# Layer-norm epilogue rebuilt: early centring of t, variance by matmul with ones, gamma per partition, new split of work between engines

A Trainium2 kernel in raw Bass, reviewed for correctness before it was run.

## The reference

~~~python
import numpy as np
import jax
import jax.numpy as jnp
def _softmax(x, axis=-1):
    return jax.nn.softmax(x, axis=axis)
def _gelu(x):
    return jax.nn.gelu(x, approximate=True)
def _silu(x):
    return jax.nn.silu(x)
def _sigmoid(x):
    return jax.nn.sigmoid(x)
def _layernorm(x, axis=-1, eps=1e-05):
    m = jnp.mean(x, axis=axis, keepdims=True)
    v = jnp.var(x, axis=axis, keepdims=True)
    return (x - m) / jnp.sqrt(v + eps)
def _scatter_add(tgt, idx, src, axis=0):
    return tgt.at[idx].add(src)
def _segment_sum(src, seg, n):
    return jax.ops.segment_sum(src, seg, n)
kernel_name = 'mk_adj_preln_d1_adj_r2_351932'
def setup_inputs(seed: int=0):
    np.random.seed(seed)
    _w = jnp.asarray
    def _rec_inputs():
        import jax
        import jax.numpy as jnp
        _gk = jax.random.key(seed)
        x = 0.0001732 + 1 * jax.random.normal(jax.random.fold_in(_gk, 1), (5120, 64), jnp.float32)
        _w = (1.0 + jnp.arange(5120, dtype=jnp.float32)) ** (-0.5)
        _w = _w / _w.mean()
        _pij = jnp.clip(0.00078125 * _w[:, None] * _w[None, :], 0.0, 1.0)
        _a = jax.random.uniform(jax.random.fold_in(_gk, 2), (5120, 5120)) < _pij
        _af = _a.astype(jnp.float32)
        _af = _af * jax.random.uniform(jax.random.fold_in(_gk, 3), (5120, 5120), jnp.float32, 0.05, 0.02)
        adj = _af
        return (x, adj)
    x, adj = _rec_inputs()
    def _L0_gnn_setup():
        import jax, jax.numpy as jnp
        import numpy as np
        N_USERS = 2048
        N_ITEMS = 3072
        EMB = 64
        LN_EPS = 1e-05
        key = jax.random.key(seed)
        ks = jax.random.split(key, 10)
        N = N_USERS + N_ITEMS
        ego = jax.random.normal(ks[0], (N, EMB), jnp.float32)
        adj = (jax.random.uniform(ks[1], (N, N), jnp.float32) < 0.01).astype(jnp.float32) * 0.02
        xav = float(np.sqrt(6.0 / (EMB + EMB)))
        W_u = jax.random.uniform(ks[2], (EMB, EMB), jnp.float32, -xav, xav)
        W_i = jax.random.uniform(ks[3], (EMB, EMB), jnp.float32, -xav, xav)
        diag_u = jax.random.uniform(ks[4], (N_USERS,), jnp.float32, 0.99, 1.01)
        diag_i = jax.random.uniform(ks[5], (N_ITEMS,), jnp.float32, 0.99, 1.01)
        par_u = jax.random.uniform(ks[6], (2,), jnp.float32, 0.0, 0.99)
        par_i = jax.random.uniform(ks[7], (2,), jnp.float32, 0.0, 0.99)
        ln_gamma = jnp.ones((EMB,), jnp.float32)
        ln_beta = jnp.zeros((EMB,), jnp.float32)
        return {'ego_embeddings': ego, 'adj': adj, 'W_u': W_u, 'diag_u': diag_u, 'par_u': par_u, 'W_i': W_i, 'diag_i': diag_i, 'par_i': par_i, 'ln_gamma': ln_gamma, 'ln_beta': ln_beta}
    _L0_gnn_all = _L0_gnn_setup()
    _L0_gnn_in = {k: v for k, v in _L0_gnn_all.items() if k in ('W_u', 'diag_u', 'par_u', 'W_i', 'diag_i', 'par_i', 'ln_gamma', 'ln_beta')}
    del _L0_gnn_all
    return {'x': x, 'adj': adj, 'L0_gnn_W_u': _L0_gnn_in['W_u'], 'L0_gnn_diag_u': _L0_gnn_in['diag_u'], 'L0_gnn_par_u': _L0_gnn_in['par_u'], 'L0_gnn_W_i': _L0_gnn_in['W_i'], 'L0_gnn_diag_i': _L0_gnn_in['diag_i'], 'L0_gnn_par_i': _L0_gnn_in['par_i'], 'L0_gnn_ln_gamma': _L0_gnn_in['ln_gamma'], 'L0_gnn_ln_beta': _L0_gnn_in['ln_beta']}
def reference(x, adj, L0_gnn_W_u, L0_gnn_diag_u, L0_gnn_par_u, L0_gnn_W_i, L0_gnn_diag_i, L0_gnn_par_i, L0_gnn_ln_gamma, L0_gnn_ln_beta):
    import jax
    import jax.numpy as jnp
    def _L0_gnn_ref(ego_embeddings, adj, W_u, diag_u, par_u, W_i, diag_i, par_i, ln_gamma, ln_beta):
        import jax, jax.numpy as jnp
        import numpy as np
        N_USERS = 2048
        N_ITEMS = 3072
        EMB = 64
        LN_EPS = 1e-05
        nu = diag_u.shape[0]
        res = ego_embeddings
        ego_u = ego_embeddings[:nu]
        ego_i = ego_embeddings[nu:]
        u = par_u[0] * par_u[1] * (diag_u[:, None] * ego_u @ W_u) + ego_u
        i = par_i[0] * par_i[1] * (diag_i[:, None] * ego_i @ W_i) + ego_i
        e = jnp.concatenate([u, i], axis=0)
        h = adj @ (adj.T @ e)
        mu = jnp.mean(h, axis=-1, keepdims=True)
        var = jnp.var(h, axis=-1, keepdims=True)
        out = (h - mu) * jax.lax.rsqrt(var + LN_EPS) * ln_gamma + ln_beta + res
        return out
    h = jnp.maximum(_layernorm(x, axis=-1), 0.0)
    x = x + _L0_gnn_ref(h, adj, L0_gnn_W_u, L0_gnn_diag_u, L0_gnn_par_u, L0_gnn_W_i, L0_gnn_diag_i, L0_gnn_par_i, L0_gnn_ln_gamma, L0_gnn_ln_beta)
    return x
_drawn_inputs = setup_inputs
def setup_inputs(seed=0):
    import zlib
    import numpy as np
    out = dict(_drawn_inputs(seed))
    spreads = {'L0_gnn_ln_gamma': (1.0, 0.2), 'L0_gnn_ln_beta': (0.0, 0.1)}
    factors = {'L0_gnn_diag_u': 8.0, 'L0_gnn_W_i': 2.924, 'L0_gnn_diag_i': 8.0}
    for name, (base, spread) in spreads.items():
        noise = np.random.default_rng([zlib.crc32(name.encode()), seed]).standard_normal(out[name].shape)
        drawn = base * np.exp(spread * noise) if base else spread * noise
        out[name] = jnp.asarray(drawn.astype(out[name].dtype))
    for name, factor in factors.items():
        out[name] = (out[name] * factor).astype(out[name].dtype)
    return out
~~~

## The kernel before

This version passed the check below.

~~~python
import itertools
from contextlib import ExitStack
import concourse.bass as bass
from concourse import mybir
P = 128
N = 5120
D = 64
N_USERS = 2048
Q = 32
QUADRANTS = P // Q
ROWS = 1024
GROUPS = N // ROWS
GT = ROWS // P
HALF = GT // 2
WIDE = 256
PANELS = N // WIDE
LAST = PANELS - 1
BLOCKS = WIDE // P
STRIPS = WIDE // Q
TURNED = GROUPS - 1
LOADED = GROUPS - 1
TILES = N // P
USER_GROUPS = N_USERS // ROWS
BANK = 512
GAMMA = TILES + 4
SMALL = GAMMA + 2 * D + 2 * P
UNITS = ((0, 4), (4, 8), (8, 16), (16, 24), (24, 32), (32, 40))
LATER = len(UNITS)
WARM = 4
LN_EPS = 1e-5
F32 = mybir.dt.float32
ALU = mybir.AluOpType
ACT = mybir.ActivationFunctionType
AX = mybir.AxisListType
def gnn_layer(nc, x, small, adj_rows, adj_cols, out):
    ctx = ExitStack()
    with ctx:
        def sb(name, shape):
            return ctx.enter_context(nc.sbuf_tensor(name, shape, F32))
        def ps(name, shape):
            return ctx.enter_context(nc.psum_tensor(name, shape, F32))
        def sem(name):
            return ctx.enter_context(nc.semaphore(name))
        natural = sb("natural", [P, 2, GROUPS, GT, WIDE])
        strips = sb("strips", [P, 2, STRIPS, TURNED, GT, Q])
        cols = sb("cols", [P, 2, 2, BLOCKS, BANK])
        xs = sb("xs", [P, TILES, D])
        e = sb("e", [P, TILES, D])
        ident = sb("ident", [P, P])
        centre = sb("centre", [P, P])
        smalls = sb("smalls", [P, SMALL])
        diag_s = smalls[:, 0:TILES]
        par = smalls[:, TILES:TILES + 4].rearrange("p (n v) -> p n v", n=2)
        gamma_s = smalls[:, GAMMA:GAMMA + D]
        beta_s = smalls[:, GAMMA + D:GAMMA + 2 * D]
        wdiag = smalls[:, GAMMA + 2 * D:SMALL].rearrange("p (n c) -> p n c", n=2)
        eps = sb("eps", [P, 1])
        idle = sb("idle", [P, 1])
        centred = sb("centred", [P, HALF, GT, D])
        squares = sb("squares", [P, 2, GT, D])
        scaled = sb("scaled", [P, 2, GT, D])
        h_in = strips[:, 1].rearrange("p c m t i -> p (c m t i)")[:, 0:TILES * D].rearrange("p (t d) -> p t d", d=D)
        total = sb("total", [P, 2, GT])
        var = sb("var", [P, 2, GT])
        rstd = sb("rstd", [P, 2, GT])
        rstd_diag = sb("rstd_diag", [P, 2, GT])
        across = sb("across", [P, 2, BANK])
        h_across = natural[:, 0, 0].rearrange("p t c -> p (t c)").rearrange("p (m k q i) -> p m k q i", m=TURNED,
                                                                            k=HALF, q=QUADRANTS)
        t_high = sb("t_high", [D, WIDE])
        t_sum = sb("t_sum", [D, WIDE])
        t = centred.rearrange("p a (b u) d -> p a b u d", b=BLOCKS)
        h_acc = ps("h_acc", [P, GROUPS, BANK])
        t_acc = ps("t_acc", [P, 2, BANK])
        s_x = [sem(f"s_x{u}") for u in range(LATER)]
        s_small = sem("s_small")
        s_natural = [[sem(f"s_natural{a}{m}") for m in range(GROUPS)] for a in range(2)]
        s_cols = [sem(f"s_cols{a}") for a in range(2)]
        s_eps = sem("s_eps")
        s_idle = sem("s_idle")
        s_zero = sem("s_zero")
        s_ident = sem("s_ident")
        s_centre_part = sem("s_centre_part")
        s_centre = sem("s_centre")
        s_scale = sem("s_scale")
        s_total = sem("s_total")
        s_centred = sem("s_centred")
        s_squares = sem("s_squares")
        s_var = sem("s_var")
        s_std = sem("s_std")
        s_rstd = sem("s_rstd")
        s_rstd_diag = sem("s_rstd_diag")
        s_h = sem("s_h")
        s_turned = sem("s_turned")
        s_positive = sem("s_positive")
        s_dhw = sem("s_dhw")
        s_e_part = sem("s_e_part")
        s_e = sem("s_e")
        s_res_part = sem("s_res_part")
        s_res = sem("s_res")
        s_first = sem("s_first")
        s_strips = sem("s_strips")
        s_t_high = sem("s_t_high")
        s_t_sum = sem("s_t_sum")
        s_t_part = sem("s_t_part")
        s_t = sem("s_t")
        s_loaded_done = sem("s_loaded_done")
        s_strips_done = sem("s_strips_done")
        s_strips_last = sem("s_strips_last")
        s_o_low = sem("s_o_low")
        s_o_high = sem("s_o_high")
        s_o_loaded = sem("s_o_loaded")
        s_o_centred = sem("s_o_centred")
        s_o_gamma = sem("s_o_gamma")
        s_o_scaled = sem("s_o_scaled")
        s_o_added = sem("s_o_added")
        s_o_done = sem("s_o_done")
        s_out = sem("s_out")
        def middle_steps(eng, step):
            with eng.Fori(1, PANELS // 2 - 1) as i:
                step(2 * i, 0, i)
                step(2 * i + 1, 1, i)
            step(LAST - 1, 0, LAST // 2)
        def firsts(g, m):
            return GROUPS * g + m + 1
        def firsts_0(g, m):
            if g == 0:
                return (1, 3, 5, 6, 7)[m]
            return (2, 4, 8, 9, 10)[m]
        def out_bank(m):
            return (t_acc[:, 0], t_acc[:, 1], h_acc[:, 0], h_acc[:, 1], h_acc[:, 2])[m]
        def strips_across(half, q):
            return (h_across[:, 2 * half:2 * half + 2, :, q:q + 2].rearrange("p m k q i -> p q (m k) i"),
                    h_acc[:, q:q + 2, 2 * P * half:2 * P * (half + 1)].rearrange("p q (k i) -> p q k i", i=Q))
        def rows_of(m):
            return slice(GT * m, GT * (m + 1))
        def unit(u):
            return slice(*UNITS[u])
        def of(buffer, u):
            lo, hi = UNITS[u]
            return buffer[:, u % 2, 0:hi - lo]
        def unit_bank(u):
            lo, hi = UNITS[u]
            return h_acc[:, u % GROUPS, 0:(hi - lo) * D]
        def centred_of(u):
            lo, hi = UNITS[u]
            at = lo // GT % HALF
            return centred[:, at, lo % GT:lo % GT + hi - lo]
        def by_tile(v):
            return v.unsqueeze(2).to_broadcast([P, v.shape[1], D])
        block = ctx.enter_context(nc.Block())
        @block.sync
        def _(sp):
            def load_x(u):
                sp.dma_start(xs[:, unit(u), :], x[:, unit(u), :]).then_inc(s_x[u], 16)
            def load_natural(g, m):
                sp.dma_start(natural[:, g % 2, m].rearrange("p t c -> p (t c)"),
                             adj_rows[g, m]).then_inc(s_natural[g % 2][m], 16)
            def load_cols(g):
                sp.dma_start(cols[:, g % 2].rearrange("p s b c -> p (s b c)"),
                             adj_cols[g]).then_inc(s_cols[g % 2], 16)
            load_x(0)
            sp.dma_start(smalls[:], small).then_inc(s_small, 16)
            load_natural(0, 0)
            load_x(3)
            load_natural(1, 0)
            load_x(4)
            load_x(5)
            for m in (1, 2):
                for g in range(2):
                    load_natural(g, m)
            for g in range(2):
                for m in (3, 4):
                    load_natural(g, m)
            load_cols(0)
            for g in range(2, PANELS):
                for m in range(GROUPS):
                    sp.wait_ge(s_first, firsts_0(g - 2, m) if g < 4 else firsts(g - 2, m))
                    if m < TURNED:
                        sp.wait_ge(s_strips, TURNED * (g - 2) + m + 1)
                    load_natural(g, m)
                if g == 2:
                    load_cols(1)
                sp.wait_ge(s_loaded_done, g - 1)
                load_cols(g)
            for m in range(GROUPS):
                if m < LOADED:
                    sp.wait_ge(s_o_added, m + 1)
                else:
                    sp.wait_ge(s_o_done, 1)
                sp.dma_start(out[:, rows_of(m), :], xs[:, rows_of(m), :]).then_inc(s_out, 16)
            sp.wait_ge(s_out, 16 * GROUPS)
        @block.gpsimd
        def _(pool):
            nc.gpsimd.memset(eps[:], LN_EPS).then_inc(s_eps, 1)
            nc.gpsimd.memset(scaled[:, 0], 0.0).then_inc(s_idle, 1)
            nc.gpsimd.memset(ident[:], 0.0).then_inc(s_zero, 1)
            pool.wait_ge(s_zero, 1)
            nc.gpsimd.affine_select(out=ident[:], in_=ident[:], compare_op=ALU.not_equal, fill=1.0, base=0,
                                    pattern=[[-1, P]], channel_multiplier=1).then_inc(s_ident, 1)
            nc.gpsimd.memset(centre[:], 0.0).then_inc(s_zero, 1)
            pool.wait_ge(s_small, 16)
            for n, (lo, hi) in enumerate(((0, N_USERS // P), (N_USERS // P, TILES))):
                nc.gpsimd.tensor_scalar(diag_s[:, lo:hi], diag_s[:, lo:hi], par[:, n, 0:1], par[:, n, 1:2],
                                        ALU.mult, ALU.mult).then_inc(s_scale, 1)
            for m in range(GROUPS):
                pool.wait_ge(s_e, LATER)
                nc.gpsimd.tensor_tensor(xs[:, rows_of(m), :], xs[:, rows_of(m), :], h_in[:, rows_of(m), :],
                                        ALU.add).then_inc(s_res_part, 1)
            for m in range(GROUPS):
                pool.wait_ge(s_res_part, m + 1)
                nc.gpsimd.tensor_tensor(xs[:, rows_of(m), :], xs[:, rows_of(m), :],
                                        beta_s.unsqueeze(1).to_broadcast([P, GT, D]),
                                        ALU.add).then_inc(s_res, 1)
            pool.wait_ge(s_zero, 2)
            pool.wait_ge(s_res, GROUPS)
            for d in range(2):
                half = slice(D * d, D * (d + 1))
                nc.gpsimd.memset(centre[half, half], -1.0 / D).then_inc(s_centre_part, 1)
            pool.wait_ge(s_centre_part, 2)
            nc.gpsimd.affine_select(out=centre[:], in_=centre[:], compare_op=ALU.not_equal, fill=1.0 - 1.0 / D,
                                    base=0, pattern=[[-1, P]], channel_multiplier=1).then_inc(s_centre, 1)
            for m in range(LOADED):
                pool.wait_ge(s_o_scaled, m + 1)
                nc.gpsimd.tensor_tensor(xs[:, rows_of(m), :], scaled[:, m % 2], xs[:, rows_of(m), :],
                                        ALU.add).then_inc(s_o_added, 1)
        @block.scalar
        def _(act):
            for u in (1, 2):
                act.dma_start(xs[:, unit(u), :], x[:, unit(u), :]).then_inc(s_x[u], 16)
            act.wait_ge(s_eps, 1)
            nc.scalar.activation(idle[:], eps[:], ACT.Sqrt)
            def square(u):
                act.wait_ge(s_centred, u + 1)
                if u >= 2:
                    act.wait_ge(s_var, u - 1)
                nc.scalar.activation(of(squares, u), centred_of(u), ACT.Square).then_inc(s_squares, 1)
            def std(n, tiles=GT):
                act.wait_ge(s_var, n + 1)
                nc.scalar.activation(var[:, n % 2, 0:tiles], var[:, n % 2, 0:tiles], ACT.Sqrt, bias=eps[:],
                                     scale=1.0 / D).then_inc(s_std, 1)
            def positive(u):
                act.wait_ge(s_turned, u + 1)
                if u >= 2:
                    act.wait_ge(s_dhw, u - 1)
                lo, hi = UNITS[u]
                nc.scalar.activation(across[:, u % 2, 0:(hi - lo) * D], unit_bank(u),
                                     ACT.Relu).then_inc(s_positive, 1)
            def layer_input(u):
                act.wait_ge(s_rstd, u + 1)
                for n, k in enumerate(range(*UNITS[u])):
                    last = nc.scalar.activation(h_in[:, k], centred_of(u)[:, n], ACT.Relu,
                                                scale=rstd[:, u % 2, n:n + 1])
                last.then_inc(s_h, 1)
            def keep_t_high(g, a, done):
                act.wait_ge(s_first, done)
                if not (isinstance(g, int) and g == 0):
                    act.wait_ge(s_t_sum, g)
                nc.scalar.copy(t_high[:], t_acc[D:2 * D, a, 0:WIDE]).then_inc(s_t_high, 1)
            def spread_t(g, a):
                act.wait_ge(s_t_part, g + 1)
                for q in range(1, QUADRANTS):
                    part = t[Q * q:Q * (q + 1), a]
                    nc.scalar.copy(part[:, :, 0:QUADRANTS - q], t[0:Q, a, :, q:QUADRANTS])
                    last = nc.scalar.copy(part[:, :, QUADRANTS - q:QUADRANTS], t[0:Q, a, :, 0:q])
                last.then_inc(s_t, 1)
            def step(g, a, half):
                keep_t_high(g, a, firsts(g, GROUPS - 1))
                spread_t(g, a)
            square(0)
            positive(0)
            std(0, 4)
            square(1)
            layer_input(0)
            positive(1)
            std(1, 4)
            square(2)
            positive(2)
            layer_input(1)
            square(3)
            std(2)
            std(3)
            positive(3)
            square(4)
            layer_input(2)
            positive(4)
            std(4)
            layer_input(3)
            square(5)
            positive(5)
            std(5)
            layer_input(4)
            layer_input(5)
            for g in range(2):
                keep_t_high(g, g, firsts_0(g, GROUPS - 1))
                spread_t(g, g)
            middle_steps(act, step)
            step(LAST, LAST % 2, LAST // 2)
            def square_out(m):
                n = LATER + m
                act.wait_ge(s_o_centred, m + 1)
                act.wait_ge(s_var, n - 1)
                nc.scalar.activation(squares[:, n % 2], out_bank(m).rearrange("p (k d) -> p k d", d=D),
                                     ACT.Square).then_inc(s_squares, 1)
                std(n)
            act.wait_ge(s_strips_last, 1)
            for half in range(2):
                nc.scalar.copy(*strips_across(half, 0)).then_inc(s_o_low, 1)
            square_out(0)
            square_out(1)
            act.wait_ge(s_loaded_done, PANELS)
            nc.scalar.copy(across[:, 0], h_acc[:, LOADED]).then_inc(s_o_loaded, 1)
            for m in range(2, GROUPS):
                square_out(m)
        @block.vector
        def _(dve):
            def row_sums(u):
                dve.wait_ge(s_x[u], 16)
                nc.vector.tensor_reduce(of(total, u), xs[:, unit(u), :], AX.X, ALU.add).then_inc(s_total, 1)
            def centre_rows(u):
                dve.wait_ge(s_total, u + 1)
                if u == LATER - 1:
                    dve.wait_ge(s_h, 2)
                nc.vector.scalar_tensor_tensor(centred_of(u), by_tile(of(total, u)), -1.0 / D, xs[:, unit(u), :],
                                               ALU.mult, ALU.add).then_inc(s_centred, 1)
            def sum_squares(n, tiles=GT):
                dve.wait_ge(s_squares, n + 1)
                nc.vector.tensor_reduce(var[:, n % 2, 0:tiles], squares[:, n % 2, 0:tiles], AX.X,
                                        ALU.add).then_inc(s_var, 1)
            def inverse_deviation(n, tiles=GT):
                dve.wait_ge(s_std, n + 1)
                if 2 <= n < LATER:
                    dve.wait_ge(s_h, n - 1)
                nc.vector.reciprocal(rstd[:, n % 2, 0:tiles], var[:, n % 2, 0:tiles]).then_inc(s_rstd, 1)
                dve.wait_ge(s_rstd, n + 1)
                return by_tile(rstd[:, n % 2, 0:tiles])
            def scale_by_diag(u):
                if u == 0:
                    dve.wait_ge(s_scale, 2)
                nc.vector.tensor_tensor(of(rstd_diag, u), of(rstd, u), diag_s[:, unit(u)],
                                        ALU.mult).then_inc(s_rstd_diag, 1)
            def embed_part(u):
                dve.wait_ge(s_rstd_diag, u + 1)
                dve.wait_ge(s_dhw, u + 1)
                nc.vector.tensor_tensor(e[:, unit(u), :], unit_bank(u).rearrange("p (k d) -> p k d", d=D),
                                        by_tile(of(rstd_diag, u)), ALU.mult).then_inc(s_e_part, 1)
            def embed(u):
                dve.wait_ge(s_e_part, u + 1)
                dve.wait_ge(s_h, u + 1)
                nc.vector.tensor_tensor(e[:, unit(u), :], e[:, unit(u), :], h_in[:, unit(u), :],
                                        ALU.add).then_inc(s_e, 1)
            def turn_strips(g, a, half, m):
                dve.wait_ge(s_natural[a][m], 16 * (half + 1))
                if isinstance(g, int) and g == 1 and m == 0:
                    dve.wait_ge(s_res_part, GROUPS)
                if not (isinstance(g, int) and g < 2):
                    dve.wait_ge(s_strips_done, g - 1)
                nc.vector.transpose(strips[:, a, :, m].rearrange("p c t i -> p t c i"),
                                    natural[:, a, m].rearrange("p t (c j) -> p t c j", j=Q)).then_inc(s_strips, 1)
            def keep_t(g, a):
                dve.wait_ge(s_t_high, g + 1)
                if not (isinstance(g, int) and g == 0):
                    dve.wait_ge(s_t_part, g)
                nc.vector.tensor_tensor(t_sum[:], t_acc[0:D, a, 0:WIDE], t_high[:], ALU.add).then_inc(s_t_sum, 1)
                dve.wait_ge(s_t_sum, g + 1)
                for d in range(D // Q):
                    last = nc.vector.transpose(t[0:Q, a, :, :, Q * d:Q * (d + 1)],
                                               t_sum[Q * d:Q * (d + 1), :].rearrange("p (b u j) -> p b u j", b=BLOCKS,
                                                                                     j=Q))
                last.then_inc(s_t_part, 1)
            def step(g, a, half):
                for m in range(TURNED):
                    turn_strips(g, a, half, m)
                keep_t(g, a)
            def deviation(u):
                inverse_deviation(u, UNITS[u][1] - UNITS[u][0])
            row_sums(0)
            centre_rows(0)
            row_sums(1)
            sum_squares(0, 4)
            centre_rows(1)
            deviation(0)
            row_sums(2)
            sum_squares(1, 4)
            scale_by_diag(0)
            centre_rows(2)
            embed_part(0)
            deviation(1)
            embed(0)
            row_sums(3)
            centre_rows(3)
            scale_by_diag(1)
            sum_squares(2)
            sum_squares(3)
            embed_part(1)
            embed(1)
            row_sums(4)
            centre_rows(4)
            deviation(2)
            scale_by_diag(2)
            deviation(3)
            embed_part(2)
            row_sums(5)
            sum_squares(4)
            embed(2)
            scale_by_diag(3)
            centre_rows(5)
            deviation(4)
            embed_part(3)
            scale_by_diag(4)
            embed(3)
            sum_squares(5)
            turn_strips(0, 0, 0, 0)
            deviation(5)
            embed_part(4)
            scale_by_diag(5)
            embed(4)
            embed_part(5)
            embed(5)
            turn_strips(0, 0, 0, 1)
            keep_t(0, 0)
            turn_strips(0, 0, 0, 2)
            turn_strips(0, 0, 0, 3)
            for m in range(TURNED):
                turn_strips(1, 1, 0, m)
            keep_t(1, 1)
            middle_steps(dve, step)
            step(LAST, LAST % 2, LAST // 2)
            dve.wait_ge(s_strips_last, 1)
            for half in range(2):
                nc.vector.tensor_copy(*strips_across(half, 2)).then_inc(s_o_high, 1)
            gamma_rows = gamma_s.unsqueeze(1).to_broadcast([P, GT, D])
            for m in range(GROUPS):
                sum_squares(LATER + m)
                if m >= 2:
                    dve.wait_ge(s_o_added, m - 1)
                nc.vector.tensor_tensor(scaled[:, m % 2], out_bank(m).rearrange("p (k d) -> p k d", d=D),
                                        gamma_rows, ALU.mult).then_inc(s_o_gamma, 1)
                r = inverse_deviation(LATER + m)
                dve.wait_ge(s_o_gamma, m + 1)
                nc.vector.tensor_tensor(scaled[:, m % 2], scaled[:, m % 2], r, ALU.mult).then_inc(s_o_scaled, 1)
            dve.wait_ge(s_o_scaled, GROUPS)
            dve.wait_ge(s_res, GROUPS)
            nc.vector.tensor_tensor(xs[:, rows_of(LOADED), :], scaled[:, LOADED % 2], xs[:, rows_of(LOADED), :],
                                    ALU.add).then_inc(s_o_done, 1)
        @block.tensor
        def _(pe):
            def warm(rounds):
                for _ in range(rounds):
                    for s in range(2):
                        nc.tensor.matmul(t_acc[D * s:D * (s + 1), 1, 0:WIDE], scaled[:, 0, 0, :],
                                         scaled[:, 0, 0:HALF, :], start=True, stop=True)
            def turn_unit(u):
                if u == 0:
                    pe.wait_ge(s_ident, 1)
                pe.wait_ge(s_centred, u + 1)
                if u >= GROUPS:
                    pe.wait_ge(s_e_part, u - GROUPS + 1)
                lo, hi = UNITS[u]
                for b in range((hi - lo) // 2):
                    last = nc.tensor.transpose(unit_bank(u)[:, P * b:P * (b + 1)],
                                               centred_of(u)[:, 2 * b:2 * b + 2, :].rearrange("p k d -> p (k d)"),
                                               ident[:])
                last.then_inc(s_turned, 1)
            def weights(u):
                if u == 0:
                    pe.wait_ge(s_small, 16)
                pe.wait_ge(s_positive, u + 1)
                lo, hi = UNITS[u]
                for b in range((hi - lo) // 2):
                    last = nc.tensor.matmul(unit_bank(u)[:, P * b:P * (b + 1)], across[:, u % 2, P * b:P * (b + 1)],
                                            wdiag[:, int(lo >= N_USERS // P)], start=True, stop=True)
                last.then_inc(s_dhw, 1)
            def first(g, a, half, m, ks=range(HALF)):
                if ks[0] == 0:
                    pe.wait_ge(s_natural[a][m], 16 * (half + 1))
                if m == 0 and not (isinstance(g, int) and g < 2):
                    pe.wait_ge(s_t_sum, g - 1)
                for k in ks:
                    for s in range(2):
                        last = nc.tensor.matmul(t_acc[D * s:D * (s + 1), a, 0:WIDE], e[:, GT * m + 2 * k + s, :],
                                                natural[:, a, m, HALF * s + k],
                                                start=(m == 0 and k == 0),
                                                stop=(m == GROUPS - 1 and k == HALF - 1))
                if ks[-1] == HALF - 1:
                    last.then_inc(s_first, 1)
            def second_loaded(g, a, half):
                pe.wait_ge(s_cols[a], 16 * (half + 1))
                pe.wait_ge(s_t, g + 1)
                for b in range(BLOCKS):
                    for s in range(2):
                        last = nc.tensor.matmul(h_acc[D * s:D * (s + 1), LOADED], t[:, a, b, 0, :], cols[:, a, s, b],
                                                start=(isinstance(g, int) and g == 0 and b == 0),
                                                stop=(isinstance(g, int) and g == LAST and b == BLOCKS - 1),
                                                skip_group_check=True)
                last.then_inc(s_loaded_done, 1)
            def second_strips(g, a):
                pe.wait_ge(s_strips, TURNED * (g + 1))
                pe.wait_ge(s_t, g + 1)
                for b, u in itertools.product(range(BLOCKS), range(QUADRANTS)):
                    for q in range(QUADRANTS):
                        part = slice(Q * q, Q * (q + 1))
                        c = QUADRANTS * b + (q + u) % QUADRANTS
                        for s in range(2):
                            rows = strips[part, a, c, :, HALF * s:HALF * (s + 1)].rearrange("p m k i -> p m (k i)")
                            last = nc.tensor.matmul(h_acc[D * s:D * (s + 1), q],
                                                    t[part, a, b, u, :], rows,
                                                    start=(isinstance(g, int) and g == 0 and b == 0 and u == 0),
                                                    stop=(isinstance(g, int) and g == LAST and b == BLOCKS - 1
                                                          and u == QUADRANTS - 1),
                                                    skip_group_check=True)
                return last
            def step(g, a, half):
                for m in range(GROUPS):
                    first(g, a, half, m)
                second_loaded(g - 1, 1 - a, half - 1 + a)
                second_strips(g - 1, 1 - a).then_inc(s_strips_done, 1)
            def out_turn(m):
                if m == 0:
                    pe.wait_ge(s_centre, 1)
                    pe.wait_ge(s_t_sum, PANELS)
                if m == LOADED:
                    pe.wait_ge(s_o_loaded, 1)
                else:
                    half = 0 if m < 2 else 1
                    pe.wait_ge(s_o_low, half + 1)
                    pe.wait_ge(s_o_high, half + 1)
                for k in range(HALF):
                    part = across[:, 0, P * k:P * (k + 1)] if m == LOADED else h_across[:, m, k].rearrange(
                        "p q i -> p (q i)")
                    last = nc.tensor.matmul(out_bank(m)[:, P * k:P * (k + 1)], part, centre[:], start=True, stop=True)
                last.then_inc(s_o_centred, 1)
            pe.wait_ge(s_idle, 1)
            warm(WARM)
            turn_unit(0)
            turn_unit(1)
            weights(0)
            turn_unit(2)
            weights(1)
            weights(2)
            pe.wait_ge(s_e, 1)
            first(0, 0, 0, 0, range(2))
            turn_unit(3)
            first(1, 1, 0, 0, range(2))
            turn_unit(4)
            weights(3)
            pe.wait_ge(s_e, 2)
            first(0, 0, 0, 0, range(2, HALF))
            first(1, 1, 0, 0, range(2, HALF))
            pe.wait_ge(s_e, 3)
            first(0, 0, 0, 1)
            turn_unit(5)
            first(1, 1, 0, 1)
            weights(4)
            weights(5)
            for m in (2, 3, 4):
                pe.wait_ge(s_e, m + 2)
                first(0, 0, 0, m)
            for m in (2, 3, 4):
                first(1, 1, 0, m)
            second_loaded(0, 0, 0)
            second_strips(0, 0).then_inc(s_strips_done, 1)
            middle_steps(pe, step)
            for m in range(GROUPS):
                first(LAST, LAST % 2, LAST // 2, m)
            second_strips(LAST - 1, 0).then_inc(s_strips_done, 1)
            second_strips(LAST, 1).then_inc(s_strips_last, 1)
            second_loaded(LAST - 1, 0, LAST // 2)
            out_turn(0)
            out_turn(1)
            second_loaded(LAST, 1, LAST // 2)
            for m in range(2, GROUPS):
                out_turn(m)
def kernel(x, adj, L0_gnn_W_u, L0_gnn_diag_u, L0_gnn_par_u, L0_gnn_W_i, L0_gnn_diag_i, L0_gnn_par_i,
           L0_gnn_ln_gamma, L0_gnn_ln_beta):
    import concourse.bacc as bacc
    import numpy as np
    from concourse.bass_utils import run_bass_kernel_spmd
    def tiles(v):
        v = np.asarray(v)
        v = np.moveaxis(v.reshape(GROUPS, 2, HALF, P, *v.shape[1:]), (3, 0, 2, 1), (0, 1, 2, 3))
        return np.ascontiguousarray(v).reshape(P, TILES, *v.shape[4:])
    by_rows = np.asarray(adj).reshape(GROUPS, GT, P, PANELS, WIDE)
    by_cols = np.asarray(adj)[ROWS * LOADED:].reshape(2, BANK, PANELS, BLOCKS, P)
    small = np.zeros((P, SMALL), np.float32)
    small[:, 0:TILES] = tiles(np.concatenate([np.asarray(L0_gnn_diag_u), np.asarray(L0_gnn_diag_i)]))
    for n, (w, v) in enumerate(((L0_gnn_W_u, L0_gnn_par_u), (L0_gnn_W_i, L0_gnn_par_i))):
        small[:, TILES + 2 * n:TILES + 2 * (n + 1)] = np.asarray(v)
        for d in range(2):
            at = GAMMA + 2 * D + P * n + D * d
            small[D * d:D * (d + 1), at:at + D] = np.asarray(w)
    small[:, GAMMA:GAMMA + D] = np.asarray(L0_gnn_ln_gamma)
    small[:, GAMMA + D:GAMMA + 2 * D] = np.asarray(L0_gnn_ln_beta)
    arrays = {
        "x": tiles(x),
        "small": small,
        "adj_rows": np.ascontiguousarray(by_rows.transpose(3, 0, 2, 1, 4)).reshape(PANELS, GROUPS, P, GT * WIDE),
        "adj_cols": np.ascontiguousarray(by_cols.transpose(2, 4, 0, 3, 1)).reshape(PANELS, P, 2 * BLOCKS * BANK),
    }
    nc = bacc.Bacc("TRN2", target_bir_lowering=False, num_devices=1)
    ins = [nc.dram_tensor(name, a.shape, F32, kind="ExternalInput").ap() for name, a in arrays.items()]
    out = nc.dram_tensor("out", (P, TILES, D), F32, kind="ExternalOutput").ap()
    gnn_layer(nc, *ins, out)
    got = run_bass_kernel_spmd(nc, [arrays], core_ids=[0]).results[0]["out"]
    got = np.moveaxis(np.asarray(got).reshape(P, GROUPS, HALF, 2, D), (1, 3, 2, 0), (0, 1, 2, 3))
    return np.ascontiguousarray(got).reshape(N, D)
~~~

## The change

The mean over features is linear in `t`, so the kernel centres each row of `t` once per panel in `keep_t`, and `h` comes out of the second product already centred. The epilogue can then take squares on ScalarE and gamma-scaled copies on VectorE straight from the transposed accumulators. Row variances come from a matmul of the squares against a two-column `ones` matrix, and plain transposes replace the centring matmuls. The final scaling, residual adds and stores are spread over VectorE, GpSimd and the SP and ACT queues to shorten the tail.

~~~diff
--- before.py
+++ after.py
@@ -22,9 +22,9 @@
 TILES = N // P
 USER_GROUPS = N_USERS // ROWS
 BANK = 512
 GAMMA = TILES + 4
-SMALL = GAMMA + 2 * D + 2 * P
+SMALL = GAMMA + 1 + D + 2 * P
 UNITS = ((0, 4), (4, 8), (8, 16), (16, 24), (24, 32), (32, 40))
 LATER = len(UNITS)
 WARM = 4
 LN_EPS = 1e-5
@@ -46,15 +46,15 @@
         cols = sb("cols", [P, 2, 2, BLOCKS, BANK])
         xs = sb("xs", [P, TILES, D])
         e = sb("e", [P, TILES, D])
         ident = sb("ident", [P, P])
-        centre = sb("centre", [P, P])
+        ones = sb("ones", [P, 2])
         smalls = sb("smalls", [P, SMALL])
         diag_s = smalls[:, 0:TILES]
         par = smalls[:, TILES:TILES + 4].rearrange("p (n v) -> p n v", n=2)
-        gamma_s = smalls[:, GAMMA:GAMMA + D]
-        beta_s = smalls[:, GAMMA + D:GAMMA + 2 * D]
-        wdiag = smalls[:, GAMMA + 2 * D:SMALL].rearrange("p (n c) -> p n c", n=2)
+        gamma_s = smalls[:, GAMMA:GAMMA + 1]
+        beta_s = smalls[:, GAMMA + 1:GAMMA + 1 + D]
+        wdiag = smalls[:, GAMMA + 1 + D:SMALL].rearrange("p (n c) -> p n c", n=2)
         eps = sb("eps", [P, 1])
         idle = sb("idle", [P, 1])
         centred = sb("centred", [P, HALF, GT, D])
         squares = sb("squares", [P, 2, GT, D])
@@ -66,23 +66,29 @@
         rstd_diag = sb("rstd_diag", [P, 2, GT])
         across = sb("across", [P, 2, BANK])
         h_across = natural[:, 0, 0].rearrange("p t c -> p (t c)").rearrange("p (m k q i) -> p m k q i", m=TURNED,
                                                                             k=HALF, q=QUADRANTS)
+        h_squares = natural[:, 0, 1].rearrange("p t c -> p (t c)").rearrange("p (m k q i) -> p m k q i", m=TURNED,
+                                                                              k=HALF, q=QUADRANTS)
+        out_std = sb("out_std", [P, TILES])
+        out_rstd = sb("out_rstd", [P, TILES])
+        t_total = sb("t_total", [Q, STRIPS])
         t_high = sb("t_high", [D, WIDE])
         t_sum = sb("t_sum", [D, WIDE])
         t = centred.rearrange("p a (b u) d -> p a b u d", b=BLOCKS)
         h_acc = ps("h_acc", [P, GROUPS, BANK])
         t_acc = ps("t_acc", [P, 2, BANK])
+        v_acc = ps("v_acc", [P, BANK])
         s_x = [sem(f"s_x{u}") for u in range(LATER)]
         s_small = sem("s_small")
         s_natural = [[sem(f"s_natural{a}{m}") for m in range(GROUPS)] for a in range(2)]
         s_cols = [sem(f"s_cols{a}") for a in range(2)]
         s_eps = sem("s_eps")
         s_idle = sem("s_idle")
         s_zero = sem("s_zero")
         s_ident = sem("s_ident")
-        s_centre_part = sem("s_centre_part")
-        s_centre = sem("s_centre")
+        s_ones_zero = sem("s_ones_zero")
+        s_ones = sem("s_ones")
         s_scale = sem("s_scale")
         s_total = sem("s_total")
         s_centred = sem("s_centred")
         s_squares = sem("s_squares")
@@ -101,18 +107,21 @@
         s_first = sem("s_first")
         s_strips = sem("s_strips")
         s_t_high = sem("s_t_high")
         s_t_sum = sem("s_t_sum")
+        s_t_turned = sem("s_t_turned")
+        s_t_total = sem("s_t_total")
         s_t_part = sem("s_t_part")
         s_t = sem("s_t")
         s_loaded_done = sem("s_loaded_done")
         s_strips_done = sem("s_strips_done")
         s_strips_last = sem("s_strips_last")
-        s_o_low = sem("s_o_low")
-        s_o_high = sem("s_o_high")
-        s_o_loaded = sem("s_o_loaded")
-        s_o_centred = sem("s_o_centred")
-        s_o_gamma = sem("s_o_gamma")
+        s_o_copied = sem("s_o_copied")
+        s_o_squares = sem("s_o_squares")
+        s_o_var = sem("s_o_var")
+        s_o_std = sem("s_o_std")
+        s_o_rstd = sem("s_o_rstd")
+        s_o_turned = sem("s_o_turned")
         s_o_scaled = sem("s_o_scaled")
         s_o_added = sem("s_o_added")
         s_o_done = sem("s_o_done")
         s_out = sem("s_out")
@@ -128,10 +137,14 @@
                 return (1, 3, 5, 6, 7)[m]
             return (2, 4, 8, 9, 10)[m]
         def out_bank(m):
             return (t_acc[:, 0], t_acc[:, 1], h_acc[:, 0], h_acc[:, 1], h_acc[:, 2])[m]
-        def strips_across(half, q):
-            return (h_across[:, 2 * half:2 * half + 2, :, q:q + 2].rearrange("p m k q i -> p q (m k) i"),
+        def out_vars(m):
+            return (v_acc, h_acc[:, 3], v_acc)[m // 2][:, 0:(2 * GT if m < LOADED else GT)]
+        def tiles_of(m):
+            return slice(GT * m, GT * min(m + 2, GROUPS))
+        def strips_across(to, half, q):
+            return (to[:, 2 * half:2 * half + 2, :, q:q + 2].rearrange("p m k q i -> p q (m k) i"),
                     h_acc[:, q:q + 2, 2 * P * half:2 * P * (half + 1)].rearrange("p q (k i) -> p q k i", i=Q))
         def rows_of(m):
             return slice(GT * m, GT * (m + 1))
         def unit(u):
@@ -182,13 +195,13 @@
                 if g == 2:
                     load_cols(1)
                 sp.wait_ge(s_loaded_done, g - 1)
                 load_cols(g)
-            for m in range(GROUPS):
-                if m < LOADED:
+            for m in (0, 1, 2, 4):
+                if m < 2:
                     sp.wait_ge(s_o_added, m + 1)
                 else:
-                    sp.wait_ge(s_o_done, 1)
+                    sp.wait_ge(s_o_done, m // 2)
                 sp.dma_start(out[:, rows_of(m), :], xs[:, rows_of(m), :]).then_inc(s_out, 16)
             sp.wait_ge(s_out, 16 * GROUPS)
         @block.gpsimd
         def _(pool):
@@ -197,9 +210,9 @@
             nc.gpsimd.memset(ident[:], 0.0).then_inc(s_zero, 1)
             pool.wait_ge(s_zero, 1)
             nc.gpsimd.affine_select(out=ident[:], in_=ident[:], compare_op=ALU.not_equal, fill=1.0, base=0,
                                     pattern=[[-1, P]], channel_multiplier=1).then_inc(s_ident, 1)
-            nc.gpsimd.memset(centre[:], 0.0).then_inc(s_zero, 1)
+            nc.gpsimd.memset(ones[:], 0.0).then_inc(s_ones_zero, 1)
             pool.wait_ge(s_small, 16)
             for n, (lo, hi) in enumerate(((0, N_USERS // P), (N_USERS // P, TILES))):
                 nc.gpsimd.tensor_scalar(diag_s[:, lo:hi], diag_s[:, lo:hi], par[:, n, 0:1], par[:, n, 1:2],
                                         ALU.mult, ALU.mult).then_inc(s_scale, 1)
@@ -211,17 +224,13 @@
                 pool.wait_ge(s_res_part, m + 1)
                 nc.gpsimd.tensor_tensor(xs[:, rows_of(m), :], xs[:, rows_of(m), :],
                                         beta_s.unsqueeze(1).to_broadcast([P, GT, D]),
                                         ALU.add).then_inc(s_res, 1)
-            pool.wait_ge(s_zero, 2)
+            pool.wait_ge(s_ones_zero, 1)
             pool.wait_ge(s_res, GROUPS)
             for d in range(2):
-                half = slice(D * d, D * (d + 1))
-                nc.gpsimd.memset(centre[half, half], -1.0 / D).then_inc(s_centre_part, 1)
-            pool.wait_ge(s_centre_part, 2)
-            nc.gpsimd.affine_select(out=centre[:], in_=centre[:], compare_op=ALU.not_equal, fill=1.0 - 1.0 / D,
-                                    base=0, pattern=[[-1, P]], channel_multiplier=1).then_inc(s_centre, 1)
-            for m in range(LOADED):
+                nc.gpsimd.memset(ones[D * d:D * (d + 1), d:d + 1], 1.0).then_inc(s_ones, 1)
+            for n, m in enumerate((0, 1, 3)):
                 pool.wait_ge(s_o_scaled, m + 1)
                 nc.gpsimd.tensor_tensor(xs[:, rows_of(m), :], scaled[:, m % 2], xs[:, rows_of(m), :],
                                         ALU.add).then_inc(s_o_added, 1)
         @block.scalar
@@ -295,24 +304,24 @@
                 keep_t_high(g, g, firsts_0(g, GROUPS - 1))
                 spread_t(g, g)
             middle_steps(act, step)
             step(LAST, LAST % 2, LAST // 2)
-            def square_out(m):
-                n = LATER + m
-                act.wait_ge(s_o_centred, m + 1)
-                act.wait_ge(s_var, n - 1)
-                nc.scalar.activation(squares[:, n % 2], out_bank(m).rearrange("p (k d) -> p k d", d=D),
-                                     ACT.Square).then_inc(s_squares, 1)
-                std(n)
+            def out_deviation(m):
+                act.wait_ge(s_o_var, m // 2 + 1)
+                nc.scalar.activation(out_std[:, tiles_of(m)], out_vars(m), ACT.Sqrt, bias=eps[:],
+                                     scale=1.0 / D).then_inc(s_o_std, 1)
             act.wait_ge(s_strips_last, 1)
-            for half in range(2):
-                nc.scalar.copy(*strips_across(half, 0)).then_inc(s_o_low, 1)
-            square_out(0)
-            square_out(1)
+            for n, (half, q) in enumerate(((0, 2), (0, 0), (1, 0), (1, 2))):
+                if n % 2:
+                    act.wait_ge(s_o_copied, n)
+                nc.scalar.activation(*strips_across(h_squares, half, q), ACT.Square).then_inc(s_o_squares, 1)
+            out_deviation(0)
             act.wait_ge(s_loaded_done, PANELS)
-            nc.scalar.copy(across[:, 0], h_acc[:, LOADED]).then_inc(s_o_loaded, 1)
-            for m in range(2, GROUPS):
-                square_out(m)
+            nc.scalar.activation(across[:, 1], h_acc[:, LOADED], ACT.Square).then_inc(s_o_squares, 1)
+            out_deviation(2)
+            out_deviation(4)
+            act.wait_ge(s_o_added, 3)
+            act.dma_start(out[:, rows_of(3), :], xs[:, rows_of(3), :]).then_inc(s_out, 16)
         @block.vector
         def _(dve):
             def row_sums(u):
                 dve.wait_ge(s_x[u], 16)
@@ -366,9 +375,15 @@
                 for d in range(D // Q):
                     last = nc.vector.transpose(t[0:Q, a, :, :, Q * d:Q * (d + 1)],
                                                t_sum[Q * d:Q * (d + 1), :].rearrange("p (b u j) -> p b u j", b=BLOCKS,
                                                                                      j=Q))
-                last.then_inc(s_t_part, 1)
+                last.then_inc(s_t_turned, 1)
+                rows = t[0:Q, a].rearrange("p b u d -> p (b u) d")
+                dve.wait_ge(s_t_turned, g + 1)
+                nc.vector.tensor_reduce(t_total[:], rows, AX.X, ALU.add).then_inc(s_t_total, 1)
+                dve.wait_ge(s_t_total, g + 1)
+                nc.vector.scalar_tensor_tensor(rows, t_total[:].unsqueeze(2).to_broadcast([Q, STRIPS, D]), -1.0 / D,
+                                               rows, ALU.mult, ALU.add).then_inc(s_t_part, 1)
             def step(g, a, half):
                 for m in range(TURNED):
                     turn_strips(g, a, half, m)
                 keep_t(g, a)
@@ -425,25 +440,41 @@
                 turn_strips(1, 1, 0, m)
             keep_t(1, 1)
             middle_steps(dve, step)
             step(LAST, LAST % 2, LAST // 2)
+            def out_scale(m):
+                if m % 2 == 0:
+                    dve.wait_ge(s_o_std, m // 2 + 1)
+                    nc.vector.reciprocal(out_rstd[:, tiles_of(m)], out_std[:, tiles_of(m)]).then_inc(s_o_rstd, 1)
+                    dve.wait_ge(s_o_rstd, m // 2 + 1)
+                dve.wait_ge(s_o_turned, m + 1)
+                if m in (2, 3):
+                    dve.wait_ge(s_o_added, m - 1)
+                if m == LOADED:
+                    dve.wait_ge(s_o_done, 1)
+                nc.vector.tensor_tensor(scaled[:, m % 2], out_bank(m).rearrange("p (k d) -> p k d", d=D),
+                                        by_tile(out_rstd[:, rows_of(m)]), ALU.mult).then_inc(s_o_scaled, 1)
+            def out_add(m):
+                dve.wait_ge(s_o_scaled, m + 1)
+                nc.vector.tensor_tensor(xs[:, rows_of(m), :], scaled[:, m % 2], xs[:, rows_of(m), :],
+                                        ALU.add).then_inc(s_o_done, 1)
             dve.wait_ge(s_strips_last, 1)
-            for half in range(2):
-                nc.vector.tensor_copy(*strips_across(half, 2)).then_inc(s_o_high, 1)
-            gamma_rows = gamma_s.unsqueeze(1).to_broadcast([P, GT, D])
-            for m in range(GROUPS):
-                sum_squares(LATER + m)
-                if m >= 2:
-                    dve.wait_ge(s_o_added, m - 1)
-                nc.vector.tensor_tensor(scaled[:, m % 2], out_bank(m).rearrange("p (k d) -> p k d", d=D),
-                                        gamma_rows, ALU.mult).then_inc(s_o_gamma, 1)
-                r = inverse_deviation(LATER + m)
-                dve.wait_ge(s_o_gamma, m + 1)
-                nc.vector.tensor_tensor(scaled[:, m % 2], scaled[:, m % 2], r, ALU.mult).then_inc(s_o_scaled, 1)
-            dve.wait_ge(s_o_scaled, GROUPS)
+            dve.wait_ge(s_small, 16)
+            for n, (half, q) in enumerate(((0, 0), (0, 2), (1, 2), (1, 0))):
+                if n % 2:
+                    dve.wait_ge(s_o_squares, n)
+                nc.vector.tensor_scalar(*strips_across(h_across, half, q), gamma_s, None,
+                                        ALU.mult).then_inc(s_o_copied, 1)
+            out_scale(0)
+            out_scale(1)
+            dve.wait_ge(s_o_squares, 5)
+            nc.vector.tensor_scalar(across[:, 0], h_acc[:, LOADED], gamma_s, None, ALU.mult).then_inc(s_o_copied, 1)
+            out_scale(2)
             dve.wait_ge(s_res, GROUPS)
-            nc.vector.tensor_tensor(xs[:, rows_of(LOADED), :], scaled[:, LOADED % 2], xs[:, rows_of(LOADED), :],
-                                    ALU.add).then_inc(s_o_done, 1)
+            out_add(2)
+            out_scale(3)
+            out_scale(4)
+            out_add(4)
         @block.tensor
         def _(pe):
             def warm(rounds):
                 for _ in range(rounds):
@@ -514,23 +545,38 @@
                 for m in range(GROUPS):
                     first(g, a, half, m)
                 second_loaded(g - 1, 1 - a, half - 1 + a)
                 second_strips(g - 1, 1 - a).then_inc(s_strips_done, 1)
+            def across_of(buffer, spare, m, k):
+                if m == LOADED:
+                    return across[:, spare, P * k:P * (k + 1)]
+                return buffer[:, m, k].rearrange("p q i -> p (q i)")
+            def out_var(m):
+                if m == 0:
+                    pe.wait_ge(s_ones, 2)
+                    pe.wait_ge(s_o_squares, 2)
+                elif m == 2:
+                    pe.wait_ge(s_o_squares, 4)
+                    pe.wait_ge(s_o_copied, 4)
+                else:
+                    pe.wait_ge(s_o_squares, 5)
+                    pe.wait_ge(s_o_std, 1)
+                for j in range(m, min(m + 2, GROUPS)):
+                    for k in range(HALF):
+                        at = GT * (j - m) + 2 * k
+                        last = nc.tensor.matmul(out_vars(m)[:, at:at + 2], across_of(h_squares, 1, j, k), ones[:],
+                                                start=True, stop=True)
+                last.then_inc(s_o_var, 1)
             def out_turn(m):
                 if m == 0:
-                    pe.wait_ge(s_centre, 1)
                     pe.wait_ge(s_t_sum, PANELS)
+                    pe.wait_ge(s_o_copied, 2)
                 if m == LOADED:
-                    pe.wait_ge(s_o_loaded, 1)
-                else:
-                    half = 0 if m < 2 else 1
-                    pe.wait_ge(s_o_low, half + 1)
-                    pe.wait_ge(s_o_high, half + 1)
+                    pe.wait_ge(s_o_copied, 5)
                 for k in range(HALF):
-                    part = across[:, 0, P * k:P * (k + 1)] if m == LOADED else h_across[:, m, k].rearrange(
-                        "p q i -> p (q i)")
-                    last = nc.tensor.matmul(out_bank(m)[:, P * k:P * (k + 1)], part, centre[:], start=True, stop=True)
-                last.then_inc(s_o_centred, 1)
+                    last = nc.tensor.transpose(out_bank(m)[:, P * k:P * (k + 1)], across_of(h_across, 0, m, k),
+                                               ident[:])
+                last.then_inc(s_o_turned, 1)
             pe.wait_ge(s_idle, 1)
             warm(WARM)
             turn_unit(0)
             turn_unit(1)
@@ -565,13 +611,17 @@
                 first(LAST, LAST % 2, LAST // 2, m)
             second_strips(LAST - 1, 0).then_inc(s_strips_done, 1)
             second_strips(LAST, 1).then_inc(s_strips_last, 1)
             second_loaded(LAST - 1, 0, LAST // 2)
+            out_var(0)
             out_turn(0)
             out_turn(1)
             second_loaded(LAST, 1, LAST // 2)
-            for m in range(2, GROUPS):
-                out_turn(m)
+            out_var(2)
+            out_turn(2)
+            out_turn(3)
+            out_var(4)
+            out_turn(4)
 def kernel(x, adj, L0_gnn_W_u, L0_gnn_diag_u, L0_gnn_par_u, L0_gnn_W_i, L0_gnn_diag_i, L0_gnn_par_i,
            L0_gnn_ln_gamma, L0_gnn_ln_beta):
     import concourse.bacc as bacc
     import numpy as np
@@ -586,12 +636,12 @@
     small[:, 0:TILES] = tiles(np.concatenate([np.asarray(L0_gnn_diag_u), np.asarray(L0_gnn_diag_i)]))
     for n, (w, v) in enumerate(((L0_gnn_W_u, L0_gnn_par_u), (L0_gnn_W_i, L0_gnn_par_i))):
         small[:, TILES + 2 * n:TILES + 2 * (n + 1)] = np.asarray(v)
         for d in range(2):
-            at = GAMMA + 2 * D + P * n + D * d
+            at = GAMMA + 1 + D + P * n + D * d
             small[D * d:D * (d + 1), at:at + D] = np.asarray(w)
-    small[:, GAMMA:GAMMA + D] = np.asarray(L0_gnn_ln_gamma)
-    small[:, GAMMA + D:GAMMA + 2 * D] = np.asarray(L0_gnn_ln_beta)
+    small[:, GAMMA] = np.tile(np.asarray(L0_gnn_ln_gamma), 2)
+    small[:, GAMMA + 1:GAMMA + 1 + D] = np.asarray(L0_gnn_ln_beta)
     arrays = {
         "x": tiles(x),
         "small": small,
         "adj_rows": np.ascontiguousarray(by_rows.transpose(3, 0, 2, 1, 4)).reshape(PANELS, GROUPS, P, GT * WIDE),
~~~

## The check

The check is the build for the chip, then a run in the instruction-level simulator with its race detector on. The run must end, and the outputs must be finite and agree with the reference within bounds. The ways it can end:

A. it passes
B. a data race: two accesses to the same memory (SBUF, PSUM or DRAM) that nothing orders, a PSUM bank conflict among them
C. a semaphore race: a wait that different increments can meet, or an increment or clear that is not ordered with a wait and can change what the wait sees
D. deadlock or hang: instructions wait on each other for ever, whether the build finds the cycle, the simulator stops, or the run times out
E. NaN or inf turns up in an output or on the way
F. wrong values: finite, but they differ from the reference by more than the check allows
G. a read of memory that was never written or still holds another tile's data, or an access out of bounds
H. the build refuses the kernel: no space, an operand or instruction that the hardware rules do not allow, or a check of the builder such as low-precision accumulation
I. the chip stops the program with an error

## The review, before the run

**PSUM bank sharing in the tail (highest risk).** ACT squares strips in the order (0,2),(0,0),(1,0),(1,2), and DVE copies in the order (0,0),(0,2),(1,2),(1,0).
- Trip 0 uses disjoint banks: ACT has 2-3 and DVE has 0-1.
- Trip 1 swaps them. ACT waits `s_o_copied` 1 and DVE waits `s_o_squares` 1.
- Trip 2 keeps each engine on its own banks, so no wait is needed.
- Trip 3 swaps again, on counts of 3.
- Each odd trip needs only the other engine's even trip, so there is no cycle.

Bank 4 is squared by ACT after `s_loaded_done` 20. DVE reads it only after `s_o_squares` 5, so the two reads never overlap.

**PE writes over read banks.**
- `out_var(2)` writes `h_acc[:, 3]` after squares 4 and copied 4. That also frees banks 0-2 for `out_turn(2)`, `out_turn(3)` and `out_turn(4)`.
- `out_var(4)` reuses `v_acc` after `s_o_std` 1, when ACT has read the first variances.
- `t_acc` is reused after `s_t_sum` 20.
- 5+2+1 banks fill PSUM exactly.
- Every new matmul has `start=True, stop=True` and nothing accumulates, so clearing a bank's bits does no harm (the Trainium skill, "PSUM — Partial Sum Buffer").

**keep_t.**
- Transposes, reduce and in-place subtract are chained by `s_t_turned`, `s_t_total` and `s_t_part`, each incremented once per panel and awaited at `g + 1`. The same-engine reads are therefore fenced.
- `t_total` is overwritten only after the earlier `dve.wait_ge(s_t_part, g)`, and that count now comes from the instruction that reads `t_total`.
- ACT's `spread_t` waits on the moved `s_t_part`, so it copies centred rows.
- PE's reads of `t` for panel g-2 precede `first(g)`, as before.

**SBUF aliases.** `h_squares` is `natural[:, 0, 1]`, 8×256 = 2048 words, and 4·4·4·32 = 2048. Its last users are panel 18's `first` and `turn_strips`. Both lie behind `s_strips_last`, since `second_strips` waits `s_strips` 80. The old users of `across` are equally far back.

**scaled and xs.**
- `scaled[:, 0]` is written for m=0, 2, 4. Write 2 waits `s_o_added` 1 and write 4 waits `s_o_done` 1.
- `scaled[:, 1]` is written for m=1, 3. Write 3 waits `s_o_added` 2.
- Pool adds rows 0, 1, 3 at `s_o_scaled` 1, 2, 4. DVE adds rows 2, 4 after `s_res` 5.

**Stores.** SP sends rows 0, 1, 2, 4 and ACT sends row 3 after `s_o_added` 3. Five DMAs give 80, the awaited `16 * GROUPS`. Only the full sum is awaited, so two queues on one semaphore are safe.

**Deadlock.** Of the squares and copies, `out_var(0)` and the first two turns need only counts of 2. `second_loaded(LAST)` follows and releases ACT's fifth square, then DVE's fifth copy, then `out_turn(4)`. DVE has made four copies before its first blocking `out_scale`. No cycle.

**Layout.**
- `ones` maps partition half s to column s, so the variance column is 8(j-m)+2k+s.
- The transpose puts element (2k+s)·64+d in the bank. Both match the host's `tiles` order.
- `SMALL` = 44+1+64+256 = 365. The `wdiag`, beta and tiled gamma offsets agree on host and device, and all are 4-byte aligned.
- `tiles_of` covers 0:16, 16:32, 32:40.

**Numerics.** Squares are taken from unscaled `h`, and gamma enters only the copy. Centring `t` is exact algebra. A row with no edges gives 0·rsqrt(eps) = 0. No NaN source and no unwritten read found.

**Build.** SBUF shrinks against the old version. `tensor_scalar` has three free dimensions, as the old `tensor_copy` did. Each DVE instruction has at most one PSUM tensor input.

**Least trust:** the swapped ACT/DVE order over `h_acc` and its hand-over to PE, which rests entirely on the two counters above.

Chances: A 89%, B 4%, C 1%, D 1%, E 0.5%, F 2%, G 0.5%, H 1.5%, I 0.5%.

Forecast: A.

## The result

The version passed the check. It also gave the right result on a Trainium2 chip.

## An earlier try

An earlier version of this change failed with a data race:

~~~text
PsumBankConflict: PSUM bank conflict (core 0): DVE READ(h_acc) and the earlier Activation READ(h_acc) both use PSUM bank 0, partitions 0-31, and nothing orders them: the earlier instruction is Activation instruction #205 and engine DVE is only synchronized with Activation instructions through #201. Two engines may not access one 2048-byte PSUM bank within the same 32-partition quadrant at the same time, reads included and whether or not their bytes overlap (here partitions 0-127 on Activation and 0-127 on DVE): the bank is one single-ported RAM per partition and the hardware does not arbitrate. On trn2 the NEFF runs to completion and NRT reports TRAINIUM_NC_ERROR_TYPE_PSUM_COLLISION (NRT_EXEC_COMPLETED_WITH_ERR, code 1004), a colliding read can return corrupted data and a colliding Activation or DVE write is mostly dropped; measured for every pairing of a PE write, an Activation read or write and a DVE read or write in one block, clean across quadrants and across banks. Order the two with a semaphore wait, or put them on different banks. (neuron-cc's scheduler fences such pairs, in a pass concourse does not run; Tile serializes the accesses to each PSUM bank.)
[cut]
~~~

From that version to this one:

~~~diff
--- before.py
+++ after.py
@@ -310,9 +310,10 @@
                 nc.scalar.activation(out_std[:, tiles_of(m)], out_vars(m), ACT.Sqrt, bias=eps[:],
                                      scale=1.0 / D).then_inc(s_o_std, 1)
             act.wait_ge(s_strips_last, 1)
-            for half in range(2):
-                for q in (2, 0):
-                    nc.scalar.activation(*strips_across(h_squares, half, q), ACT.Square).then_inc(s_o_squares, 1)
+            for n, (half, q) in enumerate(((0, 2), (0, 0), (1, 0), (1, 2))):
+                if n % 2:
+                    act.wait_ge(s_o_copied, n)
+                nc.scalar.activation(*strips_across(h_squares, half, q), ACT.Square).then_inc(s_o_squares, 1)
             out_deviation(0)
             act.wait_ge(s_loaded_done, PANELS)
             nc.scalar.activation(across[:, 1], h_acc[:, LOADED], ACT.Square).then_inc(s_o_squares, 1)
@@ -458,13 +459,14 @@
                                         ALU.add).then_inc(s_o_done, 1)
             dve.wait_ge(s_strips_last, 1)
             dve.wait_ge(s_small, 16)
-            for half in range(2):
-                for q in (0, 2):
-                    nc.vector.tensor_scalar(*strips_across(h_across, half, q), gamma_s, None,
-                                            ALU.mult).then_inc(s_o_copied, 1)
+            for n, (half, q) in enumerate(((0, 0), (0, 2), (1, 2), (1, 0))):
+                if n % 2:
+                    dve.wait_ge(s_o_squares, n)
+                nc.vector.tensor_scalar(*strips_across(h_across, half, q), gamma_s, None,
+                                        ALU.mult).then_inc(s_o_copied, 1)
             out_scale(0)
             out_scale(1)
-            dve.wait_ge(s_loaded_done, PANELS)
+            dve.wait_ge(s_o_squares, 5)
             nc.vector.tensor_scalar(across[:, 0], h_acc[:, LOADED], gamma_s, None, ALU.mult).then_inc(s_o_copied, 1)
             out_scale(2)
             dve.wait_ge(s_res, GROUPS)
~~~

## Why

The evidence is one pass in the simulator with its race detector on, a right result on the chip, and one earlier try that failed. The explanations below are read from the code except where that try is named.

**ACT and DVE reading `h_acc`.** This is the place the earlier try decides. There both engines walked the banks in alternating order with no wait between them, and the detector reported "DVE READ(h_acc) and the earlier Activation READ(h_acc) both use PSUM bank 0, partitions 0-31, and nothing orders them". Two reads were enough, and the message says that their bytes need not overlap.

The present version changes order and adds waits. ACT goes through banks 2-3, 0-1, 0-1, 2-3, from `((0, 2), (0, 0), (1, 0), (1, 2))`. DVE goes through 0-1, 2-3, 2-3, 0-1.
- Trip 0 is disjoint.
- Trips 1 and 3 swap sides behind `act.wait_ge(s_o_copied, n)` and `dve.wait_ge(s_o_squares, n)`, with n of 1 and 3. Each wait covers the other engine's previous trip.
- Trip 2 stays on the banks of trip 1, so `if n % 2` may skip it.

If the old alternating order had been kept with only these odd waits, ACT's trip 2 would return to banks 2-3. DVE's trip 1 is on those banks, and ACT would have waited only for a count of 1 (not run).

**Bank 4.** In the earlier try each engine's read of `h_acc[:, LOADED]` followed a wait for `s_loaded_done` and neither engine waited for the other's read, so the two reads were also unordered by the code. Now ACT squares first and DVE follows `dve.wait_ge(s_o_squares, 5)`. The tool text shown names only bank 0, and it is cut, so no run shows this pair failing by itself.

**What a count means.** Both new orders still finish half 0 in their first two trips. `pe.wait_ge(s_o_squares, 2)` and `pe.wait_ge(s_o_copied, 2)` therefore still mean that row groups 0 and 1 are complete. A half-1 entry among the first two of either list would let PE read strips not yet written, in `out_var` for the squares or in `out_turn` for the copies (not run).

**PE writing over banks just read.** `out_var(2)` waits for four squares and four copies before it writes `h_acc[:, 3]`. Later turns into banks 0 to 2 follow it in PE order. `out_var(4)` rewrites `v_acc` only after `pe.wait_ge(s_o_std, 1)`, when ACT has read the first variances. The wait for `s_o_squares` 5 just before it already implies this, since ACT's fifth square follows `out_deviation(0)` in ACT's order.

**Centring `t`.** The transposes, the sum and the in-place subtraction each have a semaphore counted once per panel, and each is awaited at `g + 1`. `s_t_part` moved to the subtraction, so ACT's `spread_t` copies centred rows. Left on the transposes, it would have allowed uncentred rows into the product (not run). With rows of `t` summing to zero, `h` has zero row mean up to rounding. The sum of squares with `scale=1.0 / D` is then the variance.

**`scaled` and the stores.** Slot 0 is refilled for m=2 after `s_o_added` 1 and for m=4 after `s_o_done` 1. Slot 1 is refilled for m=3 after `s_o_added` 2. Five stores of 16 make the awaited 80.

The evidence does not settle which single waits are necessary. The one failing version shown lacked the swap waits, the new bank order and the `s_o_squares` 5 wait all together.

## On a chip

The detector finds PSUM conflicts from missing ordering, whereas on the chip they depend on timing, and the skill page "PSUM — Partial Sum Buffer" reports that colliding reads can return wrong data, near the edge of the overlap even without an error. Here a Trainium2 run also gave the right result; how many runs were made, and how fast they were, is not shown.

## The review in hindsight

The forecast of A was right. The deciding step was to lay the two bank orders side by side trip by trip: "Each odd trip needs only the other engine's even trip, so there is no cycle", together with "Trip 2 keeps each engine on its own banks, so no wait is needed". It treated read against read as a conflict to be ordered, which is exactly what the earlier try failed on. It also named this swapped order as the place of least trust.

It closed bank 4 by the same means, from the `s_o_squares` 5 wait.

Two small gaps remain. It says the first turns "need only counts of 2" without showing that a count of 2 means half 0 is complete in both reordered lists. It gives the layout of `ones` but not its ordering: the zero fill is awaited through `s_ones_zero`, and PE waits for `s_ones` 2. Both hold in the code.

## What to carry to other kernels

When two engines are given the same PSUM banks to read in a rewritten epilogue, write out each engine's bank for every trip and find the wait that separates each pair that shares a bank, since two reads collide too. Swapping sides only on some trips, and staying put between them, reduces the waits, but the order of the list then carries correctness as much as the waits do. After any reordering, check again what each awaited count stands for.
